# A change to a kernel

A Trainium2 kernel in Tile for eight cores. Each change is traced through the code before it is run; then its result is given, and at the end why.

## The inputs

From the reference program:

~~~python
kernel_name = 'mk_adaln_d2_jaxref_r8_ddb0ee'
~~~

The reference program's inputs, by name, type and shape, before any split over the cores:

~~~text
L0_attn_x: bfloat16 [4, 512, 512]
L0_attn_wq: bfloat16 [512, 4096]
L0_attn_wk: bfloat16 [512, 1024]
L0_attn_wv: bfloat16 [512, 1024]
L0_attn_wo: bfloat16 [4096, 512]
L0_ffn_weight: bfloat16 [512, 512]
L0_ffn_scale_param: bfloat16 [512]
L0_c: bfloat16 [4, 512]
L0_wmod: bfloat16 [512, 3072]
L1_attn_Wq: bfloat16 [512, 512]
L1_attn_bq: bfloat16 [512]
L1_attn_Wk: bfloat16 [512, 512]
L1_attn_bk: bfloat16 [512]
L1_attn_Wv: bfloat16 [512, 512]
L1_attn_bv: bfloat16 [512]
L1_attn_Wo: bfloat16 [512, 512]
L1_attn_bo: bfloat16 [512]
L1_ffn_route_w: bfloat16 [8, 512]
L1_ffn_A: bfloat16 [8, 16, 512]
L1_ffn_Bw: bfloat16 [8, 512, 16]
L1_c: bfloat16 [4, 512]
L1_wmod: bfloat16 [512, 3072]
~~~

## The kernel

This version passes the check below. Parts that the changes do not touch are left out, as marked.

~~~python
import numpy as np
import ml_dtypes
from contextlib import ExitStack
import concourse.bass as bass
from concourse import mybir
from concourse.libnrt import (
    PhysicalAddress,
    get_dma_mask_from_physical,
    logical_to_physical_core_id,
)
BF = mybir.dt.bfloat16
H16 = mybir.dt.float16
F32 = mybir.dt.float32
U16 = mybir.dt.uint16
I16 = mybir.dt.int16
ALU = mybir.AluOpType
ACTF = mybir.ActivationFunctionType
POOL = mybir.EngineType.Pool
LN_EPS = 1e-5
THRESH = 0.001
def input_shard_spec():
    b = ("core_a", "core_b")
    return {
        "L0_attn_x": (b, None, None),
    }
def _tables():
    H, HD = 64, 128
# ... lines 28 to 55 left out
def _mask_bias():
    m = np.zeros((2, 128, 2, 4, 2, 64), np.float32)
    for p in range(2):
        qt = (np.arange(256) * 2 + p).reshape(2, 128).T
        for a in range(2):
            kt = (np.arange(256) * 2 + (p if a == 0 else 1 - p)).reshape(4, 64)
            m[p, :, :, :, a, :] = np.where(
                kt[None, None] <= qt[:, :, None, None], 0.0, -1e30
            )
    return m.reshape(2, 128, 2, 512).astype(ml_dtypes.bfloat16)
def _phys(rank_logical, arm):
    return logical_to_physical_core_id(
        rank_logical, arm.node_id_4 & 1, trn_type="TRN2"
    )
def _halves(mask, k):
    es = [e for e in range(16) if mask >> e & 1]
    n = len(es) // k
    return [sum(1 << e for e in es[i * n : (i + 1) * n]) for i in range(k)]
def kernel(tc, ins, outs):
# ... lines 75 to 84 left out
    with es:
        main = es.enter_context(tc.tile_pool(name="main", bufs=1))
        work = es.enter_context(tc.tile_pool(name="work", bufs=2))
        ps1 = ExitStack()
        ps_pool = [
            ps1.enter_context(tc.tile_pool(name="psS", bufs=1, space=bass.MemoryType.PSUM))
        ]
        def gen(shape, dt=F32):
            return ps_pool[0].tile(shape, dt, tag="gen", name="gen", bufs=2)
        def spsum(shape):
            return ps_pool[0].tile(shape, F32, tag="s", name="s", bufs=2)
        def trps(shape, dt=F32):
            return ps_pool[0].tile(shape, dt, tag="tr", name="tr", bufs=2)
        def accps(shape):
            return ps_pool[0].tile(shape, F32, tag="acc", name="acc", bufs=2)
        kt = main.tile([128, 8, 4, 2, 64], H16, name="kt")
        vc = main.tile([128, 4, 8, 129], H16, name="vc")
        modall = main.tile([128, 8, 20], F32, name="modall")
        l0 = es.enter_context(ExitStack())
        pl0 = l0.enter_context(tc.tile_pool(name="pl0", bufs=1))
        kvs = ExitStack()
        pkv = kvs.enter_context(tc.tile_pool(name="pkv", bufs=1))
        kown_t = pkv.tile([128, 8, 256], H16, name="kown")
        koth_t = pkv.tile([128, 8, 256], H16, name="koth")
# ... lines 109 to 117 left out
        warm = main.tile([16, 2], F32, name="warm")
        nc.gpsimd.memset(warm[:], 0.0)
        nc.scalar.activation(warm[:, 1:2], warm[:, 0:1], ACTF.Tanh, scale=0.5)
        crow = main.tile([36, 128], BF, name="crow")
# ... lines 122 to 126 left out
        x0 = main.tile([128, 2, 512], BF, name="x0")
        xv = ins["L0_attn_x"][0].rearrange("(t p two) d -> two p t d", two=2, p=128)
        nc.sync.dma_start(x0[:], xv[par])
        cbt = main.tile([128, 704], H16, name="cbt")
        cft = main.tile([128, 16], F32, name="cft")
# ... lines 132 to 134 left out
        ident = cbt[:, 0:128]
        identb_t = main.tile([128, 128], BF, name="identb")
        nc.vector.tensor_copy(identb_t[:], ident)
        identb = identb_t[:]
        ident32 = main.tile([128, 128], F32, name="ident32")
# ... lines 140 to 142 left out
        cmask_t = main.tile([128, 64], BF, name="cmask")
        nc.vector.tensor_copy(cmask_t[:], cbt[:, 640:704])
        cmask = cmask_t[:]
        def load_wmod(l, s):
            t = pkv.tile([128, 4, 512], BF, tag="wm", name="wm", bufs=2)
            nc.sync.dma_start(
                t[:],
                ins[f"L{l}_wmod"][:, s * 512 : (s + 1) * 512].rearrange(
                    "(k p) n -> p k n", p=128
                ),
            )
            return t
        wm_sa = load_wmod(0, 0)
        wm_ca = load_wmod(0, 1)
        wk = pkv.tile([128, 4, 1024], BF, name="wk")
        wv = pkv.tile([128, 4, 1024], BF, name="wv")
        nc.sync.dma_start(wk[:], ins["L0_attn_wk"].rearrange("(k p) n -> p k n", p=128))
        nc.sync.dma_start(wv[:], ins["L0_attn_wv"].rearrange("(k p) n -> p k n", p=128))
        wmsh = pkv.tile([128, 4, 5, 128], BF, name="wmsh")
# ... lines 162 to 170 left out
        gate_t = main.tile([1, 2], H16, name="gate_t")
        def held_dma(out, in_, held):
            if not held:
                return nc.sync.dma_start(out, in_)
            if "g" not in gate:
                gate["g"] = nc.sync.dma_start(gate_t[:], vc[64:65, 0, 0, 0:2])
            with tc.issue_after(gate["g"].ins):
                return nc.sync.dma_start(out, in_)
        def load_wq(g, held=False):
            t = pl0.tile([128, 4, 512], BF, tag="wq", name="wq", bufs=4)
            held_dma(
                t[:],
                ins["L0_attn_wq"][:, g * 512 : (g + 1) * 512].rearrange(
                    "(k p) n -> p k n", p=128
                ),
                held,
            )
            return t
        chalf = main.tile([36, 128], F32, name="chalf")
        nc.vector.tensor_scalar_mul(chalf[:], crow[:], 0.5)
        cth = main.tile([36, 128], F32, name="cth")
        nc.scalar.activation(cth[:], crow[:], ACTF.Tanh, scale=0.5)
        c32 = main.tile([36, 128], F32, name="c32")
# ... lines 194 to 196 left out
        chl = main.tile([36, 2, 128], H16, name="chl")
        nc.vector.tensor_copy(chl[:, 0], c32[:])
        nc.vector.tensor_sub(chl[:, 1], c32[:], chl[:, 0])
        psc = trps([128, 2, 36], H16)
        for hl in range(2):
            nc.tensor.transpose(psc[:, hl, :], chl[:, hl], ident[0:36, 0:36])
        cT = main.tile([128, 2, 9, 4], H16, name="cT")
        nc.vector.tensor_copy(cT[:].rearrange("p a b k -> p a (b k)"), psc[:])
        def mod_T(wm, name):
            ps = trps([128, 4, 2])
            for ch in range(4):
                for k in range(4):
# ... lines 209 to 212 left out
            t = main.tile([128, 4], F32, name=name)
# ... lines 214 to 217 left out
        def plus1(t):
            nc.vector.tensor_scalar_add(t[:], t[:], 1.0)
            return t
        def ln_stats(t, x, out_dt):
            st = work.tile([128, 6], F32, tag="st1", name="st1")
            mv = work.tile([128, 2], F32, tag="mv1", name="mv1")
            nc.vector.bn_stats(st[:], x)
            nc.vector.bn_aggr(mv[:], st[:])
            rs = work.tile([128, 1], F32, tag="rs1", name="rs1")
            nc.gpsimd.tensor_scalar_add(rs[:], mv[:, 1:2], LN_EPS)
            nc.gpsimd.tensor_tensor(rs[:], rs[:], cft[:, 2:3], op=ALU.pow)
            xn = work.tile([128, 512], out_dt, tag="xn" if out_dt == H16 else "xn32", name="xnt")
# ... lines 230 to 233 left out
        def to_hT(xns, c1, s, name):
            hT = main.tile([128, 4, 256], H16, name=name)
            for ch in range(4):
                ps = trps([128, 256], H16)
                for t in range(2):
                    nc.tensor.transpose(
                        ps[:, t * 128 : (t + 1) * 128],
                        xns[t][:, ch * 128 : (ch + 1) * 128],
                        ident,
                    )
                if ch % 2 == 0:
# ... lines 245 to 247 left out
                    )
                else:
                    nc.scalar.activation(
                        hT[:, ch, :], ps[:], ACTF.Identity,
                        scale=c1[:, ch : ch + 1], bias=s[:, ch : ch + 1],
                    )
            return hT
# ... lines 255 to 258 left out
        def rope(ps, dsts, eng=None):
            qs = work.tile([128, 2, 256], H16, tag="qs", name="qs", bufs=3)
            nc.scalar.copy(qs[:], ps[:])
            t1 = work.tile([128, 2, 256], H16, tag="t1", name="t1", bufs=2)
            t2 = work.tile([128, 2, 256], H16, tag="t2", name="t2", bufs=2)
# ... lines 264 to 271 left out
            n = 256 // len(dsts)
            for i, dst in enumerate(dsts):
                sl = slice(i * n, (i + 1) * n)
                nc.vector.tensor_add(dst, t1[:, :, sl], t2[:, :, sl])
        for hp in range(4):
            ps = gen([128, 2, 256])
            for j in range(2):
                for k in range(4):
# ... lines 280 to 284 left out
            rope(
                ps, [kown[:, hp * 2 : hp * 2 + 2, :]], nc.vector if hp % 2 else nc.gpsimd
            )
        def swap(srct, dstt, sem):
            last = None
            for arm in tc.SwitchCoreId([POOL], n=128):
                me = arm.pa.phys
                dst = me ^ 1
                pa = PhysicalAddress.from_phys(dst)
                m = get_dma_mask_from_physical(me, dst)
                last = cc.remote_dma(
                    dstt, srct, remote_sem=cc.sems[sem],
                    pid=pa.pnc, routing_id=pa.rid, dma_engine_mask=m,
                )
            return last
        swap(kown, koth, 0)
        nc.vector.memset(vc[0:64, :, :, 128:129], 1.0)
        for t in range(2):
            for half in range(2):
                ps = gen([128, 4, 128])
                for k in range(4):
                    nc.tensor.matmul(
# ... lines 307 to 310 left out
                hs = slice(half * 4, (half + 1) * 4)
                nc.scalar.copy(vc[0:64, 2 * t, hs, 0:128], ps[0:64])
                nc.vector.tensor_copy(vc[0:64, 2 * t + 1, hs, 0:128], ps[64:128])
        swap(vc[0:64], vc[64:128], 2)
        ps = trps([128, 5, 2, 4])
        for ch in range(5):
            l = 0 if ch < 2 else 4
            for k in range(4):
                nc.tensor.matmul(
# ... lines 320 to 322 left out
        msh = main.tile([128, 5, 4], F32, name="msh")
# ... lines 324 to 340 left out
        kvs.close()
        ats = ExitStack()
        pat = ats.enter_context(tc.tile_pool(name="pat", bufs=2))
        attnT = pat.tile([128, 2, 32, 128], H16, name="attnT", bufs=1)
        q1all = pat.tile([128, 32, 128], H16, name="q1all", bufs=1)
        p3s = [pl0.tile([128, 4, 128], BF, name=f"p3_{i}") for i in range(2)]
# ... lines 347 to 350 left out
        def load_nat(name):
            t = pl0.tile([128, 4, 512], BF, tag="nat", name="nat", bufs=4)
            nats[name] = t
            held_dma(t[:], ins[name].rearrange("(k p) n -> p k n", p=128), True)
            return t
        an = work.tile([128, 512], BF, tag="an", name="an", bufs=1)
        rn = work.tile([8, 512], BF, tag="rn", name="rn", bufs=1)
        bwr = work.tile([128, 4, 8, 16], BF, tag="bwr", name="bwr", bufs=1)
        def load_misc():
            held_dma(an[:], ins["L1_ffn_A"].rearrange("e r d -> (e r) d"), True)
            held_dma(rn[:], ins["L1_ffn_route_w"][:, :], True)
            for oc in range(4):
                held_dma(
                    bwr[:, oc],
                    ins["L1_ffn_Bw"][:, oc * 128 : (oc + 1) * 128, :].rearrange(
                        "e p r -> p e r"
                    ),
                    True,
                )
        def load_wo(i):
            t = pl0.tile([128, 4, 512], BF, tag="wq" if i >= 4 else "wo", name="wo", bufs=4)
            held_dma(
                t[:],
                ins["L0_attn_wo"][i * 512 : (i + 1) * 512].rearrange(
                    "(k p) n -> p k n", p=128
                ),
                True,
            )
            return t
# ... lines 380 to 383 left out
        def vecT(name):
            t = main.tile([128, 4], BF, name=name + "_r")
            nc.scalar.dma_start(t[:], ins[name].rearrange("(k p) -> p k", p=128))
            f = main.tile([128, 4], F32, name=name + "_f")
            nc.vector.tensor_copy(f[:], t[:])
            return f
        def vrow(name):
            t = main.tile([1, 512], BF, name=name + "_w")
            nc.scalar.dma_start(t[:], ins[name].rearrange("(a n) -> a n", a=1))
            return t
        modc = main.tile([128, 44], F32, name="modc")
        recs = main.tile([128, 64], F32, name="recs")
        gat = main.tile([128, 40], F32, name="gat")
        p1c = main.tile([128, 40], F32, name="p1c")
        ones32 = main.tile([128, 128], F32, name="ones32")
        ga0b = main.tile([128, 512], F32, name="ga0b")
        def rowform(col, m):
            ps = trps([m, 512])
            dg = work.tile([128, 4, 128], F32, tag="dg", name="dg", bufs=1)
            nc.vector.tensor_mul(
                dg[:], ident32[:].unsqueeze(1).to_broadcast([128, 4, 128]),
                gat[:, col : col + 4].unsqueeze(2).to_broadcast([128, 4, 128]),
            )
            for ch in range(4):
                nc.tensor.matmul(
                    ps[:, ch * 128 : (ch + 1) * 128], ones32[:, 0:m], dg[:, ch, :],
                    start=True, stop=True,
                )
            return ps
        def mod_finish():
            tmp = main.tile([128, 8, 5, 4], F32, name="modtmp")
# ... lines 415 to 424 left out
            a = main.tile([128, 40], F32, name="gate_a")
# ... lines 426 to 429 left out
            sg = main.tile([128, 40], F32, name="gate_s")
# ... lines 431 to 434 left out
            nc.vector.memset(ones32[:], 1.0)
            nc.vector.tensor_copy(ga0b[:], rowform(0, 128)[:])
        def transpose512(nat, wT, perm=False, dt=BF):
            def one(ic):
                ps = trps([128, 4, 128], dt)
                for oc in range(4):
                    nc.tensor.transpose(
                        ps[:, oc, :],
                        (nats[nat] if isinstance(nat, str) else nat)[
                            :, oc, ic * 128 : (ic + 1) * 128
                        ],
                        identb if dt == BF else ident,
                    )
                eng = nc.vector.tensor_copy if ic % 2 == 0 else nc.scalar.copy
                src = ps[:].rearrange("p a b -> p (a b)")
                dst = wT[:, ic, :]
                if perm:
                    dst = dst.rearrange("p (d g) -> p g d", g=32)
                    src = src.rearrange("p (g d) -> p g d", d=16)
                eng(dst, src)
            return [lambda ic=ic: one(ic) for ic in range(4)]
        w2T = main.tile([128, 4, 512], H16, name="w2T")
        wqT = main.tile([128, 4, 512], BF, name="wqT")
        wkT = main.tile([128, 4, 512], BF, name="wkT")
        wvT = main.tile([128, 4, 512], BF, name="wvT")
        woT = main.tile([128, 4, 512], H16, name="woT")
        rA = main.tile([128, 4, 136], BF, name="rA")
        bwT = main.tile([128, 512], H16, name="bwT")
        gbo = main.tile([1, 512], H16, name="gbo")
        bvp = main.tile([1, 512], H16, name="bvp")
        ones1 = main.tile([1, 256], H16, name="ones1")
        wsg = work.tile([128, 4, 512], H16, tag="wsg", name="wsg", bufs=1)
# ... lines 467 to 469 left out
        def prep_small():
            with tc.issue_after(anchor["act"].ins), tc.issue_after(anchor["dve"].ins):
                prep_state["bq"] = vrow("L1_attn_bq")
                prep_state["bk"] = vrow("L1_attn_bk")
                sp0 = vecT("L0_ffn_scale_param")
                borow, bvrow = vrow("L1_attn_bo"), vrow("L1_attn_bv")
            nc.vector.memset(ones1[:], 1.0)
            nc.vector.tensor_mul(gbo[:], rowform(24, 1)[:], borow[:])
            nc.vector.tensor_copy(
                bvp[:].rearrange("a (d g) -> a g d", g=32),
# ... lines 480 to 486 left out
        def prep_abs(lo, hi):
            for oc in range(lo, hi):
                nc.scalar.activation(
                    wsg[:, oc, :], wf[:, oc, :], ACTF.Abs, accum_out=asum[:, oc : oc + 1]
                )
        def prep_wsg(lo, hi):
            for oc in range(lo, hi):
                nc.scalar.activation(wsg[:, oc, :], wf[:, oc, :], ACTF.Sign)
                nc.vector.tensor_scalar_mul(
                    wsg[:, oc, :], wsg[:, oc, :], asum[:, oc : oc + 1]
                )
        def prep_wo():
            won = load_nat("L1_attn_Wo")
            won2 = work.tile([128, 4, 512], H16, tag="wsg", name="won2", bufs=1)
            for oc in range(4):
                nc.vector.tensor_scalar_mul(
                    won2[:, oc, :].rearrange("p (d h) -> p h d", h=32),
                    won[:, oc, :].rearrange("p (h d) -> p h d", d=16),
                    gat[:, 24 + oc : 25 + oc],
                )
            prep_state["won2"] = won2
        def prep_rA():
            for ic in range(4):
                ps = trps([128, 136], BF)
                nc.tensor.transpose(
                    ps[:, 0:8], rn[:, ic * 128 : (ic + 1) * 128], identb[0:8, 0:8]
                )
                nc.tensor.transpose(
                    ps[:, 8:136], an[:, ic * 128 : (ic + 1) * 128], identb
                )
                nc.vector.tensor_copy(rA[:, ic, :], ps[:])
        def prep_bw():
            bwn = work.tile([128, 4, 8, 16], H16, tag="bwn", name="bwn", bufs=1)
            for oc in range(4):
                nc.vector.tensor_scalar_mul(
                    bwn[:, oc], bwr[:, oc], gat[:, 36 + oc : 37 + oc]
                )
            psb = trps([128, 4, 128], H16)
            for oc in range(4):
                nc.tensor.transpose(
                    psb[:, oc, :], bwn[:, oc].rearrange("p e r -> p (e r)"), ident
                )
            nc.vector.tensor_copy(bwT[:], psb[:].rearrange("p a b -> p (a b)"))
        tasks = [
# ... lines 531 to 533 left out
            [lambda: prep_wsg(2, 4)] + transpose512("L1_attn_Wk", wkT),
            transpose512(wsg, w2T, dt=H16),
            transpose512("L1_attn_Wv", wvT, perm=True) + [prep_rA],
            [prep_wo, prep_bw],
            [lambda: [f() for f in transpose512(prep_state["won2"], woT, dt=H16)]],
        ]
        def stage_q(g):
            wq = wqs[g]
            qt = work.tile([128, 4, 128], H16, tag="qt", name="qt", bufs=3)
            for hp in range(2):
                ps = gen([128, 2, 256])
                for j in range(2):
                    h = hp * 2 + j
# ... lines 547 to 552 left out
                rope(
                    ps, [qt[:, h0 : h0 + 2], q1all[:, g * 4 + h0 : g * 4 + h0 + 2]],
                    nc.vector if g < 2 else None,
                )
            if g + 4 < 8:
                wqs.append(load_wq(g + 4))
            else:
                wos.append(load_wo(g))
            if g == 1:
# ... lines 562 to 568 left out
        def stage_s(t, g, qt):
            pts = []
            for c in range(2 * t + 2):
                last = c == 2 * t + 1
                q0 = 64 if last else 0
                p = p3s[(g + t) % 2] if last else pat.tile([128, 4, 128], BF, name=f"p{c}")
                s = spsum([128, 4, 128 - q0])
                nc.tensor.matmul(
                    s[:], kt[:, g, c].rearrange("p a j -> p (a j)"), qt[:, :, q0:128],
                    start=True, stop=True,
                )
                nc.scalar.activation(p[:, :, q0:128], s[:], ACTF.Exp, scale=sc0)
# ... lines 581 to 587 left out
        def stage_pv(t, g, pts):
            aq = pat.tile([128, 4, 128], H16, name="aq")
            for hp in range(2):
# ... lines 591 to 603 left out
                )
            tp = trps([128, 4, 128], H16)
            for h in range(4):
                nc.tensor.transpose(tp[:, h, :], aq[:, h, :], ident)
            anchor["act"] = nc.scalar.copy(attnT[:, t, g * 4 : (g + 1) * 4, :], tp[:])
        qts = {0: stage_q(0), 1: stage_q(1)}
        sts = {0: stage_s(0, 0, qts[0])}
        for g in range(8):
# ... lines 612 to 616 left out
            for f in tasks[g]:
                f()
        bq, bk = prep_state["bq"], prep_state["bk"]
        pl1s = {}
        S = [dict(), dict()]
        def tr4(xn, dt):
            ps = trps([128, 4, 128], dt)
            for ch in range(4):
                nc.tensor.transpose(
                    ps[:, ch, :], xn[:, ch * 128 : (ch + 1) * 128],
                    ident if dt == H16 else ident32[:],
                )
            return ps
        def c_wo(t, h0=0, h1=32):
            if h0 == 0:
                S[t]["wo"] = gen([128, 512])
            ps = S[t]["wo"]
            for h in range(h0, h1):
                nc.tensor.matmul(
                    ps[:], attnT[:, t, h, :], wos[h // 4][:, h % 4, :],
                    start=(h == 0), stop=(h == 31),
                )
            if h1 < 32:
                return
            tm = work.tile([128, 512], F32, tag="tm", name="tm", bufs=2)
            nc.vector.tensor_mul(tm[:], ps[:], ga0b[:])
            x1 = main.tile([128, 512], F32, tag=f"xa{t}", name="x1")
            nc.vector.tensor_add(x1[:], tm[:], x0[:, t, :])
            S[t]["x1"] = x1
        def mod_h(t, x, c1, sf):
            xn = ln_stats(t, x[:], H16)
            h1 = work.tile([128, 4, 128], H16, tag="h1", name="h1", bufs=2)
            pss = [trps([128, 2, 128], H16) for _ in range(2)]
            for ch in range(4):
                nc.tensor.transpose(
                    pss[ch // 2][:, ch % 2, :], xn[:, ch * 128 : (ch + 1) * 128], ident
                )
            for ch in range(4):
                ps = pss[ch // 2][:, ch % 2, :]
                if ch < 2:
                    nc.vector.tensor_scalar(
                        h1[:, ch, :], ps, c1[:, ch : ch + 1], sf[:, ch : ch + 1],
                        op0=ALU.mult, op1=ALU.add,
                    )
                else:
                    nc.scalar.activation(
                        h1[:, ch, :], ps, ACTF.Identity,
                        scale=c1[:, ch : ch + 1], bias=sf[:, ch : ch + 1],
                    )
            return h1
        def ffn_psum(t, x1):
            h1 = mod_h(t, x1, p1c[:, 8:12], modc[:, 4:8])
            po = gen([128, 512])
            for k in range(4):
                nc.tensor.matmul(
                    po[:], h1[:, k, :], w2T[:, k, :], start=(k == 0), stop=(k == 3)
                )
            return po
        def c_ffn(t):
            x1 = S[t]["x1"]
            po = ffn_psum(t, x1)
            x2 = main.tile([128, 512], F32, tag=f"xb{t}", name="x2")
            nc.vector.tensor_add(x2[:], po[:], x1[:])
            S[t]["x2"] = x2
        def c_qk(t):
            def bias(brow):
                ps = gen([128, 512])
                nc.tensor.matmul(ps[:], ones1[:, 0:128], brow[:], start=True, stop=False)
                return ps
            bps = [bias(bq), bias(bk)] if t == 1 else None
            h2 = mod_h(t, S[t]["x2"], p1c[:, 20:24], modc[:, 16:20])
            def proj(wT, ps):
                for k in range(4):
                    nc.tensor.matmul(
                        ps[:], h2[:, k, :], wT[:, k, :], start=False, stop=(k == 3)
                    )
                return ps
            pad, xT = pl1s[f"pad{t}"], pl1s["big"](f"qkT{t}")
            for i, wT in enumerate((wqT, wkT)):
                ps = proj(wT, bps[i] if bps else bias((bq, bk)[i]))
                nc.scalar.copy(
                    pad[:, i, :, 0:16], ps[:].rearrange("p (h d) -> p h d", d=16)
                )
                nc.vector.transpose(xT[:, i], pad[:, i])
            S[t]["q"], S[t]["k"] = xT[:, 0], xT[:, 1]
            ps = proj(wvT, bias(bvp))
            vn = work.tile([128, 16, 32], H16, name="vn", tag="vn", bufs=1)
            nc.scalar.copy(vn[:].rearrange("p d g -> p (d g)"), ps[:])
            nc.vector.transpose(pl1s[f"vT{t}"][:, 0:16, :], vn[:])
        def c_soft(t):
            qT, kT = S[t]["q"], S[t]["k"]
            pT = work.tile([128, 32, 32], H16, name="pT", tag="pT", bufs=1)
            for b2 in range(2):
                s = spsum([128, 16, 32])
                for ui in range(16):
                    u = b2 * 16 + ui
                    for tq in range(4):
                        r0 = tq * 32
                        nc.tensor.matmul(
                            s[r0 : r0 + 32, ui, :], qT[r0 : r0 + 16, :, u],
                            kT[r0 : r0 + 16, :, u],
                            start=True, stop=True, tile_position=(r0, r0),
                            skip_group_check=True,
                        )
                mx = work.tile([128, 16], F32, tag="mx", name="mx", bufs=2)
                nc.vector.tensor_reduce(
                    mx[:], s[:], axis=mybir.AxisListType.X, op=ALU.max
                )
                ds = work.tile([128, 16, 32], F32, tag="ds", name="ds", bufs=2)
                nc.vector.tensor_sub(
                    ds[:], s[:], mx[:].unsqueeze(2).to_broadcast([128, 16, 32])
                )
                e = work.tile([128, 16, 32], H16, tag="e", name="e", bufs=2)
                nc.scalar.activation(e[:], ds[:], ACTF.Exp, scale=0.25)
                nc.vector.scalar_tensor_tensor(
                    e[:], s[:], 4.0 * THRESH, e[:], op0=ALU.is_gt, op1=ALU.mult
                )
                nc.vector.transpose(pT[:, b2 * 16 : (b2 + 1) * 16, :], e[:])
            S[t]["pT"] = pT
        def c_pv(t):
            pl1 = pl1s["p"]
            pT, vT = S[t]["pT"], pl1s[f"vT{t}"]
            an32 = pl1.tile([128, 17, 32], F32, name=f"an32{t}", tag=f"an32{t}")
            acc = ps_pool[0].tile([128, 32, 32], F32, tag="pvacc", name="pvacc", bufs=1)
            for u in range(32):
                for tq in range(4):
                    gs = slice(tq * 32, (tq + 1) * 32)
                    nc.tensor.matmul(
                        acc[gs, u, 0:17], pT[gs, u, :], vT[gs, :, u],
                        start=True, stop=True, tile_position=(tq * 32, tq * 32),
                        skip_group_check=True,
                    )
            nc.vector.transpose(an32[:], acc[:, :, 0:17].rearrange("p u d -> p d u"))
            rec = pl1.tile([128, 32], F32, name=f"rec{t}", tag=f"rec{t}")
            nc.vector.reciprocal(rec[:], an32[:, 16, :])
            a16 = pl1.tile([128, 16, 32], H16, name=f"a16{t}", tag=f"a16{t}")
            nc.vector.tensor_mul(
                a16[:], an32[:, 0:16, :], rec[:].unsqueeze(1).to_broadcast([128, 16, 32])
            )
            tp = tr4(a16[:].rearrange("p d h -> p (d h)"), H16)
            aT = pl1.tile([128, 4, 128], H16, name=f"aT{t}", tag=f"aT{t}")
            nc.scalar.copy(aT[:], tp[:])
            ps = gen([128, 512])
            nc.tensor.matmul(ps[:], ones1[:, 0:128], gbo[:], start=True, stop=False)
            for k in range(4):
                nc.tensor.matmul(
                    ps[:], aT[:, k, :], woT[:, k, :], start=False, stop=(k == 3)
                )
            x3 = main.tile([128, 512], F32, tag=f"xa{t}", name="x3")
            nc.vector.tensor_add(x3[:], ps[:], S[t]["x2"][:])
            S[t]["x3"] = x3
        def c_moe(t):
            pl1 = pl1s["p"]
            h3 = mod_h(t, S[t]["x3"], p1c[:, 32:36], modc[:, 28:32])
            ps = gen([128, 136])
            for k in range(4):
                nc.tensor.matmul(
                    ps[:], h3[:, k, :], rA[:, k, :], start=(k == 0), stop=(k == 3)
                )
            lg = work.tile([128, 136], F32, tag="lg", name="lg")
            nc.scalar.copy(lg[:], ps[:])
            m8 = work.tile([128, 8], F32, tag="m8", name="m8")
            nc.vector.max(m8[:], ps[:, 0:8])
            i8 = work.tile([128, 8], mybir.dt.uint32, tag="i8", name="i8")
            nc.vector.max_index(i8[:], m8[:], ps[:, 0:8])
            idf = work.tile([128, 1], F32, tag="idf", name="idf")
            nc.vector.tensor_copy(idf[:], i8[:, 0:1])
            rw = work.tile([128, 8], F32, tag="rw", name="rw")
            nc.vector.tensor_scalar(
                rw[:], cft[:, 8:16], idf[:], m8[:, 0:1], op0=ALU.is_equal, op1=ALU.mult
            )
            wh = work.tile([128, 8, 16], H16, tag="wh", name="wh")
            nc.vector.tensor_mul(
                wh[:], lg[:, 8:136].rearrange("p (e r) -> p e r", r=16),
                rw[:].unsqueeze(2).to_broadcast([128, 8, 16]),
            )
            tp = trps([128, 128], H16)
            nc.tensor.transpose(tp[:], wh[:].rearrange("p e r -> p (e r)"), ident)
            whT = work.tile([128, 128], H16, tag="whT", name="whT")
            nc.vector.tensor_copy(whT[:], tp[:])
            po = gen([128, 512])
            nc.tensor.matmul(po[:], whT[:], bwT[:], start=True, stop=True)
            xo = pl1s[f"xo{t}"]
            nc.vector.tensor_add(xo[:], po[:], S[t]["x3"][:])
        for t in range(2):
            pl1s[f"vT{t}"] = main.tile([128, 17, 32], H16, name=f"vT{t}")
            nc.gpsimd.memset(pl1s[f"vT{t}"][:, 16:17, :], 1.0)
        def nat_pair(name):
            return pl0.tile([128, 2, 32, 32], H16, tag="nat", name=name, bufs=4)
        pl1s["big"] = nat_pair
        pl1s["pad0"] = nat_pair("pad0")
        nc.gpsimd.memset(pl1s["pad0"][:, :, :, 16:32], 0.0)
        def q1(g):
            return q1all[:, g * 4 : (g + 1) * 4, :]
# ... lines 811 to 827 left out
        for src, w, lo, hi in ((recs, 64, 1e-35, 1e30), (modc, 44, -1e15, 1e15)):
            ok = main.tile([128, w], F32, name=f"ok{w}")
            nc.vector.tensor_scalar(ok[:], src[:], lo, None, op0=ALU.is_gt)
            nc.vector.scalar_tensor_tensor(
                ok[:], src[:], hi, ok[:], op0=ALU.is_lt, op1=ALU.mult
            )
            mn = main.tile([128, 1], F32, name=f"okm{w}")
            nc.vector.tensor_reduce(mn[:], ok[:], axis=mybir.AxisListType.X, op=ALU.min)
            okm.append(mn)
        nc.vector.tensor_mul(okm[0][:], okm[0][:], okm[1][:])
        psk = trps([1, 1])
        nc.tensor.matmul(psk[:], okm[0][:], ones32[:, 0:1], start=True, stop=True)
        badt = main.tile([1, 1], mybir.dt.int32, name="badt")
        nc.vector.tensor_scalar(badt[:], psk[:], 127.5, None, op0=ALU.is_lt)
        c_wo(1, 28, 32)
        ps1.close()
        ps_pool[0] = es.enter_context(
            tc.tile_pool(
                name="psL1", bufs=1, space=bass.MemoryType.PSUM, reuse_waits="tile"
# ... lines 847 to 850 left out
        pl1 = es.enter_context(tc.tile_pool(name="pl1", bufs=1))
        pl1s["p"] = pl1
        pl1s["big"] = lambda name: pl1.tile([128, 2, 32, 32], H16, name=name, tag=name)
        pad = pl1.tile([128, 2, 32, 32], H16, name="pad")
        nc.gpsimd.memset(pad[:, :, :, 16:32], 0.0)
        pl1s["pad0"] = pl1s["pad1"] = pad
        for t in range(2):
            pl1s[f"xo{t}"] = pl1.tile([128, 512], BF, name=f"xo{t}")
        xr = pl1.tile([128, 2, 8, 512], BF, name="xr")
        cc2 = es.enter_context(
            tc.collective(replica_groups=[list(range(8))], shared_outs=[xr[:]], sems=2)
        )
        def stages(sts):
            for st in sts:
                for t in range(2):
                    st(t)
        bad = nc.values_load(badt[0:1, 0:1], min_val=0, max_val=1)
        c_ffn(1)
        c_qk(1)
        c_pv(0)
        c_soft(1)
        c_moe(0)
        c_pv(1)
        def send(t):
            for arm in tc.SwitchCoreId([POOL], n=128):
                me = arm.pa.phys
                lg_ = arm.logical
                rank = lg_ % 8
                dst = _phys(lg_ - rank, arm)
                pa = PhysicalAddress.from_phys(dst)
                m = _halves(get_dma_mask_from_physical(me, dst), 1)[0]
                es8 = [q for q in range(16) if m >> q & 1][:8]
                cc2.remote_dma(
                    xr[:, t, rank, :], pl1s[f"xo{t}"][:], remote_sem=cc2.sems[t],
                    pid=pa.pnc, routing_id=pa.rid,
                    dma_engine_mask=sum(1 << q for q in es8),
                )
        with tc.If(bad < 1):
            send(0)
        c_moe(1)
        with tc.If(bad < 1):
            send(1)
        def slow_path(pls):
            pl1 = pl1s["p"]
            acc2 = pl1.tile([128, 2, 512], F32, name="acc2")
            nc.vector.memset(acc2[:], 0.0)
            accs = [acc2[:, t, :] for t in range(2)]
            mb = pls.tile([128, 2, 512], BF, name="mb")
            nc.sync.dma_start(mb[:], mb_d[:][par])
            mb2 = pls.tile([128, 64], BF, name="mb2")
            nc.vector.tensor_scalar(
                mb2[:], cmask, -1.0, 1e30, op0=ALU.add, op1=ALU.mult
            )
            onesb = pls.tile([128, 128], BF, name="onesb")
            nc.vector.memset(onesb[:], 1.0)
            p1 = pls.tile([128, 4, 256], BF, name="p1")
            p3 = pls.tile([128, 4, 128], BF, name="p3")
            nc.vector.memset(p1[:, :, 0:64], 0.0)
            nc.vector.memset(p3[:, :, 0:64], 0.0)
            for g in range(8):
                wq = pl1.tile([128, 4, 512], BF, tag="swq", name="swq")
                nc.sync.dma_start(
                    wq[:],
                    ins["L0_attn_wq"][:, g * 512 : (g + 1) * 512].rearrange(
                        "(k p) n -> p k n", p=128
                    ),
                )
                wo = pl1.tile([128, 4, 512], BF, tag="swo", name="swo")
                nc.sync.dma_start(
                    wo[:],
                    ins["L0_attn_wo"][g * 512 : (g + 1) * 512].rearrange(
                        "(k p) n -> p k n", p=128
                    ),
                )
                ktg = kt[:, g]
                qt = pls.tile([128, 4, 256], H16, tag="sqt", name="sqt")
                for hp in range(2):
                    ps = gen([128, 2, 256])
                    for j in range(2):
                        h = hp * 2 + j
# ... lines 931 to 936 left out
                dgm = pls.tile([128, 2, 4, 128], BF, tag="dgm", name="dgm")
                for t in range(2):
                    for h in range(4):
                        ps = gen([128, 512])
                        nc.tensor.matmul(
                            ps[:], qt[:, h, t * 128 : (t + 1) * 128],
                            ktg.rearrange("p c a j -> p (c a j)"), start=True, stop=True,
                        )
                        sm = work.tile([128, 512], F32, tag="ds", name="sm", bufs=2)
                        nc.vector.tensor_add(sm[:], ps[:], mb[:, t, :])
                        mx = pls.tile([128, 1], F32, tag="smx", name="smx")
# ... lines 948 to 953 left out
                p0 = pls.tile([128, 4, 256], BF, tag="sp0", name="sp0")
                p2 = pls.tile([128, 4, 128], BF, tag="sp2", name="sp2")
                pb = (p0[:], p1[:], p2[:], p3[:])
                for c in range(4):
                    nq = 256 - 64 * c
                    w = (256, 256, 128, 128)[c]
                    for h in range(4):
                        s = spsum([128, nq])
                        nc.tensor.matmul(
                            s[:, 0:64], identb, mb2[:], start=True, stop=False,
                            skip_group_check=True,
                        )
                        for t in range(2):
# ... lines 967 to 970 left out
                            nc.tensor.matmul(
                                s[:, q0 - 64 * c : q1 - 64 * c], onesb[:],
                                dgm[:, t, h, q0 - t * 128 : q1 - t * 128],
                                start=False, stop=False, skip_group_check=True,
                            )
                        nc.tensor.matmul(
                            s[:], ktg[:, c].rearrange("p a j -> p (a j)"),
                            qt[:, h, 256 - nq : 256], start=False, stop=True,
                            skip_group_check=True,
                        )
                        nc.scalar.activation(pb[c][:, h, w - nq : w], s[:], ACTF.Exp, scale=sc0)
                aT = pls.tile([128, 4, 256], H16, tag="saT", name="saT")
                for t in range(2):
                    aq = pls.tile([128, 4, 128], H16, tag="saq", name="saq")
                    for h in range(4):
                        pv = gen([128, 129])
                        blocks = (
                            [(0, p0[:, h, 0:128]), (1, p1[:, h, 0:128])]
                            if t == 0
                            else [
                                (0, p0[:, h, 128:256]),
                                (1, p1[:, h, 128:256]),
# ... lines 993 to 1001 left out
                        rec = pls.tile([128, 1], F32, tag="srec", name="srec")
                        nc.vector.reciprocal(rec[:], pv[:, 128:129])
                        nc.vector.tensor_scalar_mul(aq[:, h, :], pv[:, 0:128], rec[:])
                    tp = trps([128, 4, 128], H16)
                    for h in range(4):
                        nc.tensor.transpose(tp[:, h, :], aq[:, h, :], ident)
                    nc.scalar.copy(aT[:, :, t * 128 : (t + 1) * 128], tp[:])
                for t in range(2):
                    ps = gen([128, 512])
                    for h in range(4):
                        nc.tensor.matmul(
                            ps[:], aT[:, h, t * 128 : (t + 1) * 128], wo[:, h, :],
                            start=(h == 0), stop=(h == 3),
                        )
                    nc.vector.tensor_add(accs[t], ps[:], accs[t])
            gabs = work.tile([128, 512], F32, tag="h32", name="gabs", bufs=2)
            gr = rowform(12, 128)
            nc.scalar.activation(gabs[:], gr[:], ACTF.Abs, scale=1e6)
            BIG = 3.3e38
            for t in range(2):
                x1 = main.tile([128, 512], F32, tag=f"xa{t}", name="x1s")
                nc.vector.tensor_mul(x1[:], accs[t], ga0b[:])
                nc.vector.tensor_add(x1[:], x1[:], x0[:, t, :])
                po = ffn_psum(t, x1)
                yf = pl1.tile([128, 2, 512], F32, tag="swq", name="yf")
                y, f1 = yf[:, 0, :], yf[:, 1, :]
                nc.vector.tensor_copy(y, po[:])
                f2 = pl1.tile([128, 512], F32, tag="an320", name="f2")
                nc.vector.tensor_scalar(f1, y, -BIG, None, op0=ALU.is_lt)
                nc.vector.scalar_tensor_tensor(
                    f1, y, BIG, f1, op0=ALU.is_gt, op1=ALU.subtract
                )
                nc.vector.tensor_mul(f1, f1, gabs[:])
                nc.vector.tensor_scalar(f2[:], y, -BIG, None, op0=ALU.is_ge)
                fin = pl1.tile([128, 512], mybir.dt.uint32, tag="an321", name="fin")
                nc.vector.scalar_tensor_tensor(
# ... lines 1038 to 1040 left out
                x2 = main.tile([128, 512], F32, tag=f"xb{t}", name="x2s")
                nc.vector.tensor_add(x2[:], f2[:], x1[:])
                S[t]["x2"] = x2
            stages((c_qk, c_soft, c_pv, c_moe))
            send(0)
            send(1)
        with tc.If(bad > 0):
            with tc.tile_pool(name="slow", bufs=1) as pls:
                slow_path(pls)
        pid0 = nc.partition_id()
        ov = out.rearrange("b (t p two) d -> t p b (two d)", two=2, p=128)
        with tc.If(pid0 == 0) as cmp:
            for t in range(2):
                cc2.wait_inc(cc2.sems[t], 64, acquire=[xr[:, t]])
                for hb in range(2):
                    eng = nc.sync if hb == 0 else nc.scalar
                    eng.dma_start(
                        ov[t][:, hb * 2 : hb * 2 + 2],
# ... lines 1059 to 1061 left out
~~~

## The check

Each version is built for the chip and then run in the instruction-level simulator with its race detector on. The run must end, and the outputs must be finite and agree with the reference within bounds. A version can fail by a data race, a semaphore race, a deadlock, NaN or inf, wrong values, a read of memory that it has not written, or a refusal by the build. The simulator fills memory that was never written with NaN and refuses most reads of bytes that still belong to an earlier tile. Tile gives a tile its slot at its first write; tiles of one tag take their slots in the order in which the code first writes them, while other ready work may be reordered; a deadlock over slots is found when the kernel is built. The race detector takes semaphore waits and drains, with what follows from them, as order. Queue order serves between TensorE's matmuls and transposes, except in the row-tile case below; on another engine it does not order a compute instruction's write after an earlier compute instruction's read, whatever the distance. It also counts as data races, when nothing orders them, two engines on one PSUM bank and 32-partition quadrant, reads included; two matmuls from different row tiles of one tiling mode into one bank and quadrant; and two Pool instructions in which different Q7 cores both read or both write the same 16 partitions, the cores being counted from each operand's start partition. A wait on an engine's compute instruction covers its earlier compute instructions. Most reads of SBUF or PSUM bytes last written under another tensor's name are refused, padding included.

## Change 1, to the kernel above

~~~diff
--- before.py
+++ after.py
@@ -397,8 +397,8 @@
         p1c = main.tile([128, 40], F32, name="p1c")
         ones32 = main.tile([128, 128], F32, name="ones32")
         ga0b = main.tile([128, 512], F32, name="ga0b")
-        def rowform(col, m):
-            ps = trps([m, 512])
+        def rowform(col, m, mk=None):
+            ps = (mk or trps)([m, 512])
             dg = work.tile([128, 4, 128], F32, tag="dg", name="dg", bufs=1)
             nc.vector.tensor_mul(
                 dg[:], ident32[:].unsqueeze(1).to_broadcast([128, 4, 128]),
@@ -627,15 +627,25 @@
                     ident if dt == H16 else ident32[:],
                 )
             return ps
+        def fill(t, ins, n):
+            if t == 0 or ps_pool[0] is None or not pl1s.get("fill"):
+                return
+            ps = ps_pool[0].tile([128, 512], F32, tag="fill", name="fill", bufs=1)
+            with tc.issue_after(ins.ins):
+                for _ in range(n):
+                    nc.tensor.matmul(
+                        ps[:], ident, w2T[:, 0, :], start=True, stop=True
+                    )
         def c_wo(t, h0=0, h1=32):
             if h0 == 0:
                 S[t]["wo"] = gen([128, 512])
             ps = S[t]["wo"]
             for h in range(h0, h1):
-                nc.tensor.matmul(
+                mm = nc.tensor.matmul(
                     ps[:], attnT[:, t, h, :], wos[h // 4][:, h % 4, :],
                     start=(h == 0), stop=(h == 31),
                 )
+            S[t]["wo_mm"] = mm
             if h1 < 32:
                 return
             tm = work.tile([128, 512], F32, tag="tm", name="tm", bufs=2)
@@ -668,9 +678,10 @@
             h1 = mod_h(t, x1, p1c[:, 8:12], modc[:, 4:8])
             po = gen([128, 512])
             for k in range(4):
-                nc.tensor.matmul(
+                mm = nc.tensor.matmul(
                     po[:], h1[:, k, :], w2T[:, k, :], start=(k == 0), stop=(k == 3)
                 )
+            fill(t, mm, 9)
             return po
         def c_ffn(t):
             x1 = S[t]["x1"]
@@ -712,12 +723,14 @@
                     u = b2 * 16 + ui
                     for tq in range(4):
                         r0 = tq * 32
-                        nc.tensor.matmul(
+                        mm = nc.tensor.matmul(
                             s[r0 : r0 + 32, ui, :], qT[r0 : r0 + 16, :, u],
                             kT[r0 : r0 + 16, :, u],
                             start=True, stop=True, tile_position=(r0, r0),
                             skip_group_check=True,
                         )
+                if b2 == 1:
+                    fill(t, mm, 8)
                 mx = work.tile([128, 16], F32, tag="mx", name="mx", bufs=2)
                 nc.vector.tensor_reduce(
                     mx[:], s[:], axis=mybir.AxisListType.X, op=ALU.max
@@ -741,11 +754,12 @@
             for u in range(32):
                 for tq in range(4):
                     gs = slice(tq * 32, (tq + 1) * 32)
-                    nc.tensor.matmul(
+                    mm = nc.tensor.matmul(
                         acc[gs, u, 0:17], pT[gs, u, :], vT[gs, :, u],
                         start=True, stop=True, tile_position=(tq * 32, tq * 32),
                         skip_group_check=True,
                     )
+            fill(t, mm, 8)
             nc.vector.transpose(an32[:], acc[:, :, 0:17].rearrange("p u d -> p d u"))
             rec = pl1.tile([128, 32], F32, name=f"rec{t}", tag=f"rec{t}")
             nc.vector.reciprocal(rec[:], an32[:, 16, :])
@@ -759,9 +773,10 @@
             ps = gen([128, 512])
             nc.tensor.matmul(ps[:], ones1[:, 0:128], gbo[:], start=True, stop=False)
             for k in range(4):
-                nc.tensor.matmul(
+                mm = nc.tensor.matmul(
                     ps[:], aT[:, k, :], woT[:, k, :], start=False, stop=(k == 3)
                 )
+            fill(t, mm, 9)
             x3 = main.tile([128, 512], F32, tag=f"xa{t}", name="x3")
             nc.vector.tensor_add(x3[:], ps[:], S[t]["x2"][:])
             S[t]["x3"] = x3
@@ -770,9 +785,10 @@
             h3 = mod_h(t, S[t]["x3"], p1c[:, 32:36], modc[:, 28:32])
             ps = gen([128, 136])
             for k in range(4):
-                nc.tensor.matmul(
+                mm = nc.tensor.matmul(
                     ps[:], h3[:, k, :], rA[:, k, :], start=(k == 0), stop=(k == 3)
                 )
+            fill(t, mm, 5)
             lg = work.tile([128, 136], F32, tag="lg", name="lg")
             nc.scalar.copy(lg[:], ps[:])
             m8 = work.tile([128, 8], F32, tag="m8", name="m8")
@@ -864,6 +880,7 @@
             for st in sts:
                 for t in range(2):
                     st(t)
+        pl1s["fill"] = True
         bad = nc.values_load(badt[0:1, 0:1], min_val=0, max_val=1)
         c_ffn(1)
         c_qk(1)
@@ -891,6 +908,7 @@
         with tc.If(bad < 1):
             send(1)
         def slow_path(pls):
+            pl1s["fill"] = False
             pl1 = pl1s["p"]
             acc2 = pl1.tile([128, 2, 512], F32, name="acc2")
             nc.vector.memset(acc2[:], 0.0)
@@ -1015,7 +1033,7 @@
                         )
                     nc.vector.tensor_add(accs[t], ps[:], accs[t])
             gabs = work.tile([128, 512], F32, tag="h32", name="gabs", bufs=2)
-            gr = rowform(12, 128)
+            gr = rowform(12, 128, gen)
             nc.scalar.activation(gabs[:], gr[:], ACTF.Abs, scale=1e6)
             BIG = 3.3e38
             for t in range(2):
~~~

### Trace

1. The hunks, in order.
 - `rowform` gains `mk`; the PSUM tile comes from `(mk or trps)([m, 512])`.
 - New helper `fill`: a PSUM tile [128, 512] F32, tag `fill`, `bufs=1`, in `ps_pool[0]`; `n` matmuls of `ident` with `w2T[:, 0, :]`, under `issue_after`. `c_wo` keeps its last matmul in `S[t]["wo_mm"]`.
 - `ffn_psum`: `mm` kept, `fill(t, mm, 9)`.
 - `c_soft`: `mm` kept, `fill(t, mm, 8)` at `b2 == 1`.
 - `c_pv`, acc part: `fill(t, mm, 8)`.
 - `c_pv`, output part: `fill(t, mm, 9)`.
 - `c_moe`: `fill(t, mm, 5)`.
 - `pl1s["fill"] = True` before `bad = nc.values_load`.
 - `pl1s["fill"] = False` at the head of `slow_path`.
 - `gr = rowform(12, 128, gen)` in the slow path: tag `gen` in place of `tr`.

2. When does `fill` emit? It returns for `t == 0`, and while `pl1s.get("fill")` is unset. The flag is set after `psL1` is opened, so earlier calls of `c_ffn`, `c_soft` or similar stages in the first PSUM pool emit nothing, and no `fill` tag enters `psS`. After the flag: `c_ffn(1)` emits 9, `c_qk(1)` none, `c_pv(0)` none, `c_soft(1)` 8, `c_moe(0)` none, `c_pv(1)` 8 and then 9, `c_moe(1)` 5. That is 39 matmuls over five tiles of one tag. `slow_path` is called after all these and clears the flag, so the slow path emits none.

3. Are the operands legal? `ident = cbt[:, 0:128]` is fp16, and so is `w2T[:, 0, :]`, a [128, 512] slice of `w2T = main.tile([128, 4, 512], H16)`. The output is [128, 512] fp32, 2,048 bytes, which is one bank; the Trainium skill's PSUM page allows one matmul at most one bank. TensorE reads SBUF and writes PSUM. Closed.

4. Who writes those bytes first? `transpose512(wsg, w2T, dt=H16)` writes `w2T`; all four of its columns of work are in `tasks`, run in the `g` loop before `c_ffn(1)`. `ident` is used from the start. Nothing reads the fill tile, so NaN cannot leave it. Each fill matmul has `start=True`, so no old bits matter.

5. Does `issue_after` or the single slot make a cycle? `issue_after(ins.ins)` orders the fill after an earlier TensorE instruction. The next fill tile takes the slot after the earlier fill matmuls, which are earlier TensorE work; nothing else accesses that tile. No back edge exists. The argument `ins` shadows the kernel's `ins` only inside `fill`; `.ins` is read as in `gate["g"].ins`. Closed.

6. Do the row-tiled matmuls of `c_soft` and `c_pv` collide with fills? They write tags `s` and `pvacc`; a fill writes tag `fill`. With distinct banks there is no shared bank. This rests on the fill having its own bank, which leads to the bank count.

7. The bank count of `psL1`, a pool made with `bufs=1` but with bufs given per tag. The helpers `gen`, `spsum` and `trps` look up `ps_pool[0]`, so they allocate there.
 - `gen`: [128, 512] F32, 2,048 bytes, `bufs=2`: 2 banks.
 - `s`: [128, 16, 32] F32, 2,048 bytes, `bufs=2`: 2 banks.
 - `pvacc`: [128, 32, 32] F32, 4,096 bytes, `bufs=1`: 2 banks.
 - `tr`, before the change: largest tile is `rowform`'s [128, 512] F32, 2,048 bytes, `bufs=2`: 2 banks.
 The sum before is 8 banks, 16 KiB per partition, exactly all of PSUM by the Trainium skill's PSUM page. `accps` belongs to the earlier pool; no printed stage here uses `acc`.

8. After the change `fill` adds 2,048 bytes, `bufs=1`: one bank. What does `rowform(12, 128, gen)` give back? The `tr` tiles still made in `psL1` are `pss` at [128, 2, 128] H16, 512 bytes; `tr4`'s and the slow path's `tp` at [128, 4, 128] H16, 1,024 bytes; and `c_moe`'s `tp` at [128, 128] H16, 256 bytes. The largest is now 1,024 bytes. In raw bytes two such slots are 2,048 bytes, and 4,096 + 4,096 + 4,096 + 2,048 + 2,048 = 16,384, which would fit exactly.

9. Do two `tr` slots pack into one bank? PSUM slots are padded to one bank, and two live tiles do not share a bank. A 1,024-byte slot therefore still takes 2,048 bytes, and `tr` with `bufs=2` still takes 2 banks. The count is 2 + 2 + 2 + 2 + 1 = 9 banks, 18,432 bytes against 16,384. The move of `rowform` to `gen` saves nothing under that padding.

10. Could the left-out lines change the count? Lines 847 to 850 follow the opening of `psL1` and must hold its two closing parentheses; they cannot remove the tags that later printed lines request. `ps1.close()` has already freed `psS`, and without that the 8 banks of step 7 would not fit either. Every tag of step 7 is requested from the same pool: `gen`, `s`, `tr` and `pvacc` by `c_ffn` to `c_moe`, and `fill` by the changed code.

11. If slots were packed instead, what would follow? `pss` would be two `tr` tiles in one bank; in `mod_h`, VectorE reads `pss[0]` (`ch < 2`) while ScalarE reads `pss[1]`. The PSUM page says two engines reading one bank and quadrant at once collide. That would need order across tiles, which no printed line shows. The author's packing would therefore trade the space fault for a possible bank conflict, unless bank-level dependencies cover both tiles.

12. The rest of the slow path: `gr` now sits in `gen`, and is read by `nc.scalar.activation(gabs[:], gr[:], ...)` before later `gen` tiles rotate over the two slots. Each earlier `gen` tile there is consumed by its `tensor_add`. Its shape and dtype suit the tag. `S[t]["wo_mm"]` is only a Python value. Both close.

13. Weighing: operands, sources, order and numerics of the fills all close. The bank total does not: nine banks are requested of eight, met when pools are laid out, before anything runs. The doubt is whether the padding applies per slot; if half-bank slots pack, the space fits and a pass or a bank conflict remains. The forecast is a refusal by the build for lack of PSUM space.

Verdict before the run: the build refuses it (chance of passing: 30 in 100).

### Result

The version was refused by the build.

~~~text
ValueError: Not enough space for pool "psL1" with 18 kb per partition, max_allocated=0 in MemoryType.PSUM. There was 8 banks left
Pool allocated at kernel.py:962
~~~

## Trying a fix

Step 9 found this fault. The message's 18 kb for `psL1` is its nine banks, against the 8 banks left; tag `fill` sets it off. A repair must cost no bank. `gen` supplies that: full-array matmuls only, whereas `s` also takes row-tiled ones.

~~~diff
--- before.py
+++ after.py
@@ -631,5 +631,5 @@
             if t == 0 or ps_pool[0] is None or not pl1s.get("fill"):
                 return
-            ps = ps_pool[0].tile([128, 512], F32, tag="fill", name="fill", bufs=1)
+            ps = gen([128, 512])
             with tc.issue_after(ins.ins):
                 for _ in range(n):
~~~

With no `fill` tag, `gen`, `s`, `tr` and `pvacc` need two banks each, eight in all. The new risk is slots: a fill may wait for the reader of an older `gen` tile, but that reader precedes the fill in the code and needs no later fill. At most one result tile is held beside a fill, and `bps` holds two only where no fill is emitted. Successive full-array writes have queue order, so a pass is likely. Chance of passing: 84 in 100.

The patched version passed the check.

The run confirms the count: without the fifth tag `psL1` fits, no slot deadlock arises, and the check passes, though not on a chip. The patch cures the fault and keeps all fills, but they give up their own slot and share two with results. "full-array matmuls only" is wrong as worded: `ones1[:, 0:128]` contracts over one partition. Moving `rowform` to `gen` saves no bank and was not tested alone.

## Why change 1 failed

The deciding rule is the Trainium skill's PSUM page: 8 banks of 2 KiB per partition. Tile pads each PSUM slot to a whole bank, so a tag costs whole banks times its `bufs`. Smaller `tr` tiles therefore paid for nothing. Before the change the pool fitted because its four printed tags filled all eight banks and there was no fifth.

On a chip. The build refuses this version, so no program exists and nothing reaches a chip.

The trace in hindsight. The forecast of a refusal was right, and the bank count of steps 7 and 9 decided it.

Step 12 has one false remark: "Each earlier `gen` tile there is consumed by its `tensor_add`". The `pv` tile is read by `nc.vector.reciprocal` and `nc.vector.tensor_scalar_mul`, and the consumers of the `gen` tiles in the slow path's `hp` loop are in left-out lines. Step 7 is wrong that "`accps` belongs to the earlier pool": like the other helpers it looks up `ps_pool[0]`, and what keeps `acc` out of the count is that no printed line calls it once `psL1` is open. The verdict rests on neither remark.

Step 10's point that the earlier pool had been freed is confirmed by the banks that were left. The doubt of step 13 is settled: half-bank slots do not pack, so the case of step 11 did not arise. The refusal leaves steps 3 to 6 without a run that tests them. The patched version ran with the same fill operands and passed, but its fills write `gen` tiles, so it does not test the separate slot of steps 5 and 6.

To carry over. When a change adds a PSUM tag to a pool, count slots in whole banks per tag times `bufs`; shrinking a tile that already fits in one bank frees no bank.
